# A change to a kernel

A Trainium2 kernel in raw Bass. Each change is traced through the code before it is run; then its result is given, and at the end why.

## The inputs

From the reference program:

~~~python
kernel_name = 'mk_flamingo_gated_d1_seqx_r4_28e059'
~~~

The reference program's inputs, by name, type and shape:

~~~text
x: float32 [16, 256, 512]
ctx_2048: float32 [16, 256, 512]
g_xattn: float32 [1]
g_ffn: float32 [1]
L0_xattn_time_decay: float32 [512]
L0_xattn_time_first: float32 [512]
L0_ffn_router: float32 [512, 8]
L0_ffn_w_up_gate: float32 [8, 512, 704]
L0_ffn_w_down: float32 [8, 352, 512]
L0_ffn_shared_w_up_gate: float32 [512, 2816]
L0_ffn_shared_w_down: float32 [1408, 512]
~~~

## The kernel

This version passes the check below. Parts that the changes do not touch are left out, as marked.

~~~python
from collections import namedtuple
from contextlib import ExitStack
import concourse.bass as bass
from concourse import mybir
F32, F16, U32 = mybir.dt.float32, mybir.dt.float16, mybir.dt.uint32
ALU, ACT, AX = mybir.AluOpType, mybir.ActivationFunctionType, mybir.AxisListType
P = 128
BATCH, STEPS, D = 16, 256, 512
KT = D // P
TILES = BATCH * STEPS // P
UNITS = BATCH
UT = STEPS // P
UN = UT * P
GT = 4
GROUPS = TILES // GT
NTOK = TILES * P
SEG = P + 1
E, TOPK, I, J = 8, 2, 352, 1408
CAP = -(-(NTOK * TOPK * 5) // (E * 4))
ET = CAP // P
CH = 256
EC = CAP // CH
IT = -(-I // P)
IM = [min(P, I - P * m) for m in range(IT)]
# ... lines 25 to 29 left out
WCH = 2 * KT + IT
# ... lines 31 to 33 left out
FIRST_HELD = UNITS - HELD
# ... lines 35 to 63 left out
class Unit(namedtuple("Unit", "n i")):
# ... lines 65 to 74 left out
    def fixed(self):
        return isinstance(self.n, int)
    def shift(self, d):
        return Unit(self.n, self.i + d)
    def exists(self):
        return not self.fixed or 0 <= self.v < UNITS
# ... lines 81 to 94 left out
            if o % JT == s and u.shift(-(o // JT)).exists()]
def key(u, s):
    return (u.v, s) if u.fixed else None
def build(nc, x, ctx_in, g_x, g_f, t_decay, t_first, router, w_ug, w_dn, s_ug, s_dn, out):
    es = ExitStack()
    with es:
        def sb(name, shape, dt):
            return es.enter_context(nc.sbuf_tensor(name, shape, dt))
        def pb(name, shape):
# ... lines 104 to 110 stand in the diff
        wreg = sb("wreg", [P, JT * 3 * 1024], F16)
        HW = JT * 2 * UN
        hreg = sb("hreg", [P, 3 * HW], F16)
        xT = sb("xT", [P, 2, 2, KT, UN], F16)
        srng = sb("srng", [P, 3, UN], F32)
        wkv = sb("wkv", [P, 7700], F32)
        wsp = hreg[:, 2 * HW:2 * HW + 2 * (1024 + 3 * D)].bitcast(F32)
        sU = wreg[:, 0:JT * 2048].rearrange("p (m g h k c) -> p m g h k c", m=JT, g=2, h=2, k=KT)
        sD = wreg[:, JT * 2048:JT * 3072].rearrange("p (j h c) -> p j h c", j=JT, h=2)
        hh = hreg[:, :].rearrange("p (u j h t) -> p u j h t", u=3, j=JT, h=2)
        ust = ([acc[:, (16 + 2 * m) * D:(18 + 2 * m) * D] for m in range(8)] +
               [hreg[:, HW + 2048 * r:HW + 2048 * (r + 1)].bitcast(F32) for r in range(2)] + [wsp[:, 0:1024]])
        ust = [t.rearrange("p (g k c) -> p g k c", g=2, k=KT) for t in ust]
        dst = ([acc[:, (12 + j) * D:(13 + j) * D] for j in range(4)] +
               [acc[:, (8 + j) * D:(9 + j) * D] for j in range(4)] +
               [wsp[:, 1024 + D * j:1024 + D * (j + 1)] for j in range(3)])
        at = [0]
        def carve(words):
            a = wkv[:, at[0]:at[0] + words]
            at[0] += words
            return a
        ctxb = [carve(D) for _ in range(2)]
        kbuf = carve(D)
        ek = carve(D)
        scan_in = carve(2 * KT * SEG).rearrange("p (n k s) -> p n k s", n=2, k=KT)
        scan_out = carve(2 * KT * SEG).rearrange("p (n k s) -> p n k s", n=2, k=KT)
        nd = carve(2 * D).rearrange("p (n k t) -> p n k t", n=2, k=KT)
        decay = carve(KT * SEG).rearrange("p (k s) -> p k s", k=KT)
        xln = [carve(D) for _ in range(2)]
        x16 = [carve(D).bitcast(F16) for _ in range(2)]
        assert at[0] == 7700
        UW = 2 * 2 * KT * I
        EW = UW + IT * 2 * D
        ebuf = [wkv[:, 0:EW // 2].bitcast(F16), acc[:, 0:EW // 2].bitcast(F16)]
        eU = [b[:, 0:UW].rearrange("p (g h k c) -> p g h k c", g=2, h=2, k=KT) for b in ebuf]
        eD = [b[:, UW:EW].rearrange("p (j h c) -> p j h c", j=IT, h=2) for b in ebuf]
        at[0] = EW // 2
# ... lines 148 to 154 stand in the diff
            fr[0] += words
# ... lines 156 to 162 stand in the diff
        didx = freed(E * ET).bitcast(U32)
        wslot = freed(E * ET)
        eidx = freed(4 * ET).bitcast(U32).rearrange("p (a b s) -> p a b s", a=2, b=2)
        assert fr[0] <= FIRST_HELD * UT * D
        tab_rows = srng[0:2 * KT, 1, 0:P]
        prefw = srng[:, 0, 0:2 * P].rearrange("p (m r) -> p m r", m=2)
        ident = sb("ident", [P, P], F32)
        pref = sb("pref", [P, 2, P], F16)
        iotae = sb("iotae", [P, E], F32)
# ... lines 172 to 174 left out
        rt_w = sb("rt_w", [P, 2, KT, E], F16)
# ... lines 176 to 192 left out
        ohs = sb("ohs", [P, GT, E], F16)
        ohx = sb("ohx", [P, GT + 1, E], F16)
# ... lines 195 to 200 left out
        zslot = hreg[0:E * ET // 2, 0:8 * P].bitcast(F32).rearrange("p (s n) -> p s n", n=2)
        PU = [pb(f"PU{r}", [P, 2 * UN]) for r in range(3)]
        PD = [pb(f"PD{r}", [P, 512]) for r in range(2)]
        PT = pb("PT", [P, 512])
        PR = pb("PR", [P, 512])
        PL = pb("PL", [P, 512])
        sp_waits = sem("sp_waits"); dve_waits = sem("dve_waits"); pool_waits = sem("pool_waits"); act_waits = sem("act_waits")
        tab_in = sem("tab_in"); tab_turned = sem("tab_turned")
        const_in = sem("const_in"); pmade = sem("pmade"); tabs = sem("tabs")
        exps = sem("exps"); consts = sem("consts"); rhi = sem("rhi"); rlo = sem("rlo")
        x_in = [[sem(f"x_in{p}{k}") for k in range(UT)] for p in range(2)]; v_in = [sem(f"v_in{r}") for r in range(2)]
        bn_done = [sem(f"bn{n}") for n in range(2)]; inv_done = [sem(f"inv{n}") for n in range(2)]
        k_norm = sem("k_norm"); k_turned = sem("k_turned"); v_turned = sem("v_turned"); v_used = sem("v_used")
        ek_ready = sem("ek_ready"); k2_ready = sem("k2_ready")
        d_used = sem("d_used"); scanned_d = sem("scanned_d"); summed_d = sem("summed_d"); nd_ready = sem("nd_ready")
# ... lines 216 to 222 stand in the diff
        wd_in = [sem(f"wd_in{r}") for r in range(JT)]
        wu_sc = sem("wu_sc"); wu_hi = sem("wu_hi"); wu_lo = sem("wu_lo")
        wd_sc = sem("wd_sc"); wd_hi = sem("wd_hi"); wd_lo = sem("wd_lo")
        up_ready = sem("up_ready"); silu_done = sem("silu_done"); h_ready = sem("h_ready")
        hhi_ready = sem("hhi_ready"); hlo_ready = sem("hlo_ready")
        down_ready = sem("down_ready"); down_added = sem("down_added")
        rsteps = sem("rsteps"); pos_ready = sem("pos_ready"); diff_ready = sem("diff_ready"); wexp_ready = sem("wexp_ready")
        tr_steps = sem("tr_steps")
# ... lines 231 to 238 stand in the diff
        ehhi_ready = sem("ehhi_ready"); ehlo_ready = sem("ehlo_ready")
        edown_ready = sem("edown_ready"); ostaged = sem("ostaged")
        rows_added = [sem(f"rows_added{r}") for r in range(2)]; stage_free = sem("stage_free"); moe_started = sem("moe_started")
        sums_in = sem("sums_in")
        combined = sem("combined"); out_stored = sem("out_stored")
        def acc_tile(c):
            return acc[:, bass.ds(c * D, D)]
        block = es.enter_context(nc.Block())
        x_rows, ctx_rows, out_rows = (t.rearrange("b t d -> (b t) d") for t in (x, ctx_in, out))
# ... lines 248 to 258 left out
        def _(sp):
            def wait_alone(s, v):
                sp.wait_ge(s, v)
                sp.sem_inc(sp_waits, 1)
            def load_x(u, k):
                c = u.tile(k)
                sp.dma_start(acc_tile(c), x_rows[bass.ds(c * P, P), :]).then_inc(x_in[u.par][k], 16)
            def load_ctx(c, r):
                sp.dma_start(ctxb[r], ctx_rows[bass.ds(c * P, P), :]).then_inc(v_in[r], 16)
            def load_u(m):
                for g in range(2):
                    sp.dma_start(ust[m][:, g], ug_v[:, g, m]).then_inc(wu_in[m], 16)
            def load_d(j):
                sp.dma_start(dst[j], dn_v[:, j]).then_inc(wd_in[j], 16)
            def turn_and_store(u, k):
                c = u.tile(k)
                wait_alone(xlo_ready, c + 1)
                if not (u.fixed and u.v < 2):
# ... lines 277 to 283 stand in the diff
                             acc[:, bass.ds(u.v * UT * D, UT * D)].rearrange("p (j d) -> p j d", j=UT)).then_inc(moe_started, 16)
            def unit(u, first=0):
                for s in range(first, JT):
                    if s == 1 and not (u.fixed and not 2 <= u.v < FIRST_HELD + 2):
                        start_sums(u.shift(-2))
                    for v, k in tiles_at("turn_v", u, s):
                        if v.shift(1).exists():
                            wait_alone(v_turned, v.tile(k) + 1)
                            load_ctx(v.tile(k) + 2, k)
                    for m in W_LOAD_AT.get(key(u, s), ()):
                        load_u(m)
                    for v, k in tiles_at("split_x", u, s):
                        turn_and_store(v, k)
                        if v.shift(2).exists():
                            if u.fixed and u.v in (1, 2):
                                sp.wait_ge(wd_lo, 5 if u.v == 1 and k == 0 else 6 if u.v == 1 else JT)
                                sp.wait_ge(wu_lo, JT)
# ... lines 301 to 303 left out
                    if key(u, s) == (0, 7):
                        sp.wait_ge(pmade, PMADE)
                        sp.dma_start(moe_d[NTOK - HTILES * P:NTOK + 2 * P, :].rearrange("(p a) (b c) -> p (a b) c", p=P, c=P),
# ... lines 307 to 318 left out
            with sp.Fori(*LOOP) as n:
                for i in range(2):
                    unit(Unit(n, i))
            for v in range(2 * LOOP[1], UNITS - 1):
                unit(Unit(0, v))
            def load_chunk(e, p, q):
                w = WCH * e + q
                r = (p + q) % 2
# ... lines 327 to 333 stand in the diff
                    sp.dma_start(wst[r][:, 0:I], src).then_inc(ew_in[r], 16)
                else:
# ... lines 336 to 349 stand in the diff
            sp.dma_start(sums, moe_d[held:NTOK, :].rearrange("(j p) d -> p j d", p=P)).then_inc(sums_in, 16)
            for lo in range(0, held, held // 2):
                sp.dma_start(out_rows[lo:lo + held // 2, :].rearrange("(p a) d -> p (a d)", p=P),
                             moe_d[lo:lo + held // 2, :].rearrange("(p a) d -> p (a d)", p=P)).then_inc(out_stored, 16)
            for c in range(FIRST_HELD * UT, TILES):
                sp.wait_ge(down_added, c + 1)
                sp.dma_start(out_rows[c * P:(c + 1) * P, :], acc[:, c * D:(c + 1) * D]).then_inc(out_stored, 16)
# ... lines 357 to 363 stand in the diff
            made_n = [0]
            def chain(ins):
                made_n[0] += 1
                ins.then_inc(pmade, 1)
                pool.wait_ge(pmade, made_n[0])
            chain(pool.memset(ident[:, :], 0.0))
            chain(pool.affine_select(out=ident[:, :], in_=ident[:, :], compare_op=ALU.not_equal, fill=1.0, base=0,
                                     pattern=[[-1, P]], channel_multiplier=1))
# ... lines 372 to 384 left out
            pool.iota(zslot[:, :, 0], pattern=[[1, 2 * P]], base=NTOK, channel_multiplier=0,
# ... lines 386 to 388 left out
            def wait_alone(s, v):
                pool.wait_ge(s, v)
                pool.sem_inc(pool_waits, 1)
            def inv_std(n, c):
                wait_alone(bn_done[n], 2 * c + 2)
                if not (isinstance(c, int) and c == 0):
# ... lines 395 to 401 left out
            def factors(c):
                first = isinstance(c, int) and c == 0
                if first:
# ... lines 405 to 407 left out
                if not first:
# ... lines 409 to 411 left out
                if not first:
# ... lines 413 to 422 left out
            def send_slots(r, t):
                if t == 0:
                    wait_alone(rsteps, r.end)
                for k in range(TOPK):
                    pool.indirect_dma_start(
                        out=slot_d, out_offset=bass.IndirectOffsetOnAxis(ap=sidx[:, 2 * t + k:2 * t + k + 1], axis=0),
                        in_=stw[:, k, t, :], in_offset=None).then_inc(slots_sent, 16)
            def split_up_lo(m):
                pool.wait_ge(wu_hi, m + 1)
                pool.tensor_tensor(sU[:, m, :, 1], ust[m], sU[:, m, :, 0], ALU.subtract).then_inc(wu_lo, 1)
            def split_down_lo(m):
                pool.wait_ge(wd_hi, m + 1)
                pool.tensor_tensor(sD[:, m, 1], dst[m], sD[:, m, 0], ALU.subtract).then_inc(wd_lo, 1)
            def unit(u, first=0):
                for s in range(first, JT):
# ... lines 438 to 451 left out
                    if u.par == 0 and s > 6 and not (u.fixed and (u.v < 2 or u.v == UNITS - 2)):
                        send_slots(group_route(u.half - 1), s - 7)
                    if u.fixed and u.v == UNITS - 3 and s > 8:
                        send_slots(group_route(u.half), s - 9)
                    if u.fixed and u.v == UNITS - 2 and s in (0, 2):
# ... lines 457 to 461 left out
            with pool.Fori(*LOOP) as n:
                for i in range(2):
                    unit(Unit(n, i))
            for v in range(2 * LOOP[1], UNITS - 1):
                unit(Unit(0, v))
            for r in LAST:
                for t in range(UT):
                    send_slots(r, t)
            pool.wait_ge(slots_sent, 16 * TOPK * TILES)
# ... lines 471 to 477 stand in the diff
            def take_indices(e, p):
# ... lines 479 to 491 stand in the diff
                    pool.sem_inc(stage_free, 1)
                for s in range(ET):
# ... lines 494 to 502 stand in the diff
                        in_=ostage[s % 2], in_offset=None, compute_op=ALU.add).then_inc(rows_added[s % 2], 16)
                    if s >= 1:
                        retire(s - 1)
# ... lines 506 to 512 stand in the diff
            expert(E - 2, 0)
            expert(E - 1, 1, last=True)
        @block.scalar
        def _(act):
            for n, t in enumerate((t_first, t_decay)):
                act.dma_start(tab_rows[n * KT:(n + 1) * KT, :], t.rearrange("(k c) -> k c", c=P)).then_inc(tab_in, 16)
            act.dma_start(gates[:, 0:1], g_x.partition_broadcast(P)).then_inc(const_in, 16)
            act.dma_start(gates[:, 1:2], g_f.partition_broadcast(P)).then_inc(const_in, 16)
            act.dma_start(rt_f[:, :, :], router.rearrange("(k p) e -> p k e", p=P)).then_inc(const_in, 16)
            act.wait_ge(consts, 2)
            act.activation(decay[:, :, 1], PR[:, KT:2 * KT], ACT.Exp).then_inc(exps, 1)
# ... lines 524 to 526 left out
            def wait_alone(s, v):
                act.wait_ge(s, v)
                act.sem_inc(act_waits, 1)
            def split_down_hi(m):
                act.wait_ge(wd_in[m], 16)
                act.activation(dst[m], dst[m], ACT.Copy, scale=WS).then_inc(wd_sc, 1)
                act.wait_ge(wd_sc, m + 1)
                act.activation(sD[:, m, 0], dst[m], ACT.Copy).then_inc(wd_hi, 1)
            def split_up_hi(m):
                act.wait_ge(wu_in[m], 32)
                act.activation(ust[m], ust[m], ACT.Copy, scale=WS).then_inc(wu_sc, 1)
                act.wait_ge(wu_sc, m + 1)
                act.activation(sU[:, m, :, 0], ust[m], ACT.Copy).then_inc(wu_hi, 1)
            def norm_k(c):
                if not (isinstance(c, int) and c == 0):
                    wait_alone(k_turned, c)
                wait_alone(inv_done[0], 3 * c + 3)
                act.activation(kbuf, acc_tile(c), ACT.Identity, bias=nmr[:, 0:1], scale=rstd[:, 0:1]).then_inc(k_norm, 1)
            def exp_k(c):
                act.wait_ge(k_turned, c + 1)
                if not (isinstance(c, int) and c == 0):
                    act.wait_ge(k2_ready, c)
                act.activation(ek, PT[:, :], ACT.Exp).then_inc(ek_ready, 1)
# ... lines 550 to 556 stand in the diff
                act.activation(x16[k][:, 0:D], acc_tile(c), ACT.Identity, bias=nmr[:, 1:2],
                               scale=rstd[:, 1:2]).then_inc(xhi_ready, 1)
            def gate_factors():
                act.wait_ge(const_in, 16 * 3)
                act.activation(gates[:, 2:4], gates[:, 0:2], ACT.Tanh).then_inc(exps, 1)
                act.activation(rt_w[:, 0], rt_f[:, :, :], ACT.Copy, scale=WS).then_inc(rhi, 1)
            def exp_diff(r):
                act.wait_ge(diff_ready, r.i + 1)
                act.activation(wexp[:, 1, 0:r.nt], wexp[:, 0, 0:r.nt], ACT.Exp, scale=1.0 / WS).then_inc(wexp_ready, 1)
# ... lines 566 to 573 left out
            def hidden_hi(u, m, buf):
                n = JT * u.v + m
                r = m % SP_N
                if m == 0:
                    if u.fixed and u.v == 0:
                        act.wait_ge(slots_zeroed, 16)
                    elif u.fixed and u.v == 1:
                        act.wait_ge(wu_lo, JT)
                    elif buf < 2:
# ... lines 583 to 587 left out
                act.activation(hh[:, buf, m, 0, :], srng[:, r, :], ACT.Copy).then_inc(hhi_ready, 1)
            def buf_of(u):
                return 2 if u.fixed and u.v == UNITS - 1 else u.par
            def unit(u, first=0, also=None):
                for s in range(first, JT):
# ... lines 593 to 600 left out
                    if u.fixed and u.v >= UNITS - 2:
                        if s == (6 if u.v == UNITS - 2 else 2):
                            exp_diff(LAST[u.par])
                    elif u.par == 1 and s == 7 and not (u.fixed and u.v < 0):
# ... lines 605 to 609 left out
                    if not (u.fixed and u.v < 0):
                        if s > 0:
                            hidden_hi(u, s - 1, buf_of(u))
                        elif not (u.fixed and u.v == 0):
# ... lines 614 to 620 left out
            with act.Fori(*LOOP) as n:
                for i in range(2):
                    unit(Unit(n, i))
            for v in range(2 * LOOP[1], UNITS - 1):
                unit(Unit(0, v))
            def weights_hi(e, p, q, half):
                r = (p + q) % 2
                act.wait_ge(ew_in[r], 16 * (WCH * half + (WCH * p + q) // 2 + 1))
                if q < 2 * KT:
                    act.activation(eU[p][:, q % 2, 0, q // 2], wst[r][:, 0:I], ACT.Copy, scale=WS).then_inc(ew_hi, 1)
# ... lines 631 to 645 stand in the diff
                r = (p + j + m) % 2
                M = IM[m]
                act.wait_ge(eup_ready, n + 1)
                if not (isinstance(e, int) and n < 2):
                    act.wait_ge(ehlo_ready, n - 1)
                act.activation(esr[r][0:M, :], PU[r][0:M, 0:CH], ACT.Silu, scale=1.0 / WS).then_inc(esilu_done, 1)
                act.wait_ge(eh_ready, n + 1)
                act.activation(eh[0:M, (p + j) % 2, m, 0, :], esr[r][0:M, :], ACT.Copy).then_inc(ehhi_ready, 1)
            def stage_out(e, p, j):
                cc = EC * e + j
                for t in range(2):
                    act.wait_ge(edown_ready, 2 * cc + t + 1)
                    act.wait_ge(stage_free, 2 * cc + t + 1)
                    act.activation(ostage[t], PD[t][:, :], ACT.Copy, scale=wslot[:, bass.ds(2 * cc + t, 1)]).then_inc(ostaged, 1)
            def expert(e, p, half, last=False):
                for j in range(EC):
                    for m in range(IT):
                        q = IT * j + m
                        if not last and q < WCH:
                            weights_hi(e + 1, 1 - p, q, half + p)
                        if j + 1 < EC:
# ... lines 667 to 683 stand in the diff
            expert(E - 2, 0, E // 2 - 1)
            expert(E - 1, 1, E // 2 - 1, last=True)
        @block.tensor
        def _(pe):
            def turn(dst, src):
                for kt in range(KT):
                    mm = pe.transpose(dst[:, kt * P:(kt + 1) * P], src[:, kt * P:(kt + 1) * P], ident[:, :])
                return mm
            def turn_k(u, k):
# ... lines 693 to 696 left out
                elif k == 1:
                    pe.wait_ge(ek_ready, 1)
                turn(PT, kbuf).then_inc(k_turned, 1)
            def turn_v(u, k):
# ... lines 701 to 706 left out
                turn(PR, ctxb[k]).then_inc(v_turned, 1)
            def turn_y(u, k):
                c = u.tile(k)
                pe.wait_ge(y_done, c + 1)
                if u.fixed and u.v == UNITS - 1 and k == 1:
# ... lines 712 to 714 left out
                turn(PT, nd[:, 0].rearrange("p k t -> p (k t)")).then_inc(y_turned, 1)
            def logits(u, k):
                c = u.tile(k)
                pe.wait_ge(x_turned[k], 16 * (u.v + 1))
                if isinstance(c, int) and c == 0:
# ... lines 720 to 722 left out
                if k == 1 and u.fixed and u.v == UNITS - 1:
                    pe.wait_ge(rsteps, LAST[0].base + LAST[0].pre + 1)
                elif k == 1 and u.par == 0 and not (u.fixed and u.v == 0):
                    r = group_route(u.half - 1)
                    pe.wait_ge(rsteps, r.base + r.pre + 1)
                for hl in range(2):
                    for kt in range(KT):
                        mm = pe.matmul(PL[:, 0:2 * E], xT[:, u.par, hl, kt, k * P:(k + 1) * P], rt_w[:, :, kt, :],
                                       start=(hl == 0 and kt == 0), stop=(hl == 1 and kt == KT - 1))
                mm.then_inc(logits_ready, 1)
# ... lines 733 to 737 left out
            def up_pair(u, m, attend):
# ... lines 739 to 749 left out
                for gu in range(2):
                    for kt in range(KT):
                        for a, b in ((0, 0), (0, 1), (1, 0)):
                            if done == 9:
                                attend()
                            mm = pe.matmul(PU[r][:, gu * UN:(gu + 1) * UN], sU[:, m, gu, a, kt, :], xT[:, u.par, b, kt, :],
                                           start=(kt == 0 and a + b == 0), stop=(kt == KT - 1 and a == 1))
                            done += 1
                mm.then_inc(up_ready, 1)
            def down_block(u, j):
                if u.fixed and u.v == 0:
                    pe.wait_ge(wd_lo, j + 1)
                elif j == 0:
                    pe.wait_ge(down_added, UT * u.v)
                pe.wait_ge(hlo_ready, JT * u.v + j + 1)
                for t in range(UT):
                    for a, b in ((0, 0), (0, 1), (1, 0)):
                        mm = pe.matmul(PD[t][:, :], hh[:, u.par, j, a, t * P:(t + 1) * P], sD[:, j, b, :],
                                       start=(j == 0 and a + b == 0), stop=(j == JT - 1 and a == 1))
                    if j == JT - 1:
                        mm.then_inc(down_ready, 1)
            def unit(u, first=0):
                for s in range(first, JT):
                    for v, k in tiles_at("turn_k", u, s):
                        turn_k(v, k)
                    def attend():
# ... lines 776 to 781 left out
                        if u.fixed and u.v >= UNITS - 2:
                            if s == (7 if u.v == UNITS - 2 else 2):
                                positions(LAST[u.par], TILES - 1 + u.par)
                        elif u.par == 1 and s == 7 and not (u.fixed and u.v < 0):
# ... lines 786 to 793 left out
                            down_block(u.shift(-1), s)
            pe.wait_ge(pmade, PMADE)
            pe.wait_ge(tab_in, 32)
            pe.transpose(PR[:, 0:2 * KT], tab_rows, ident[0:2 * KT, 0:2 * KT]).then_inc(tab_turned, 1)
            unit(Unit(0, -2), 1)
            for v in range(-1, 2):
                unit(Unit(0, v))
            with pe.Fori(*LOOP) as n:
                for i in range(2):
# ... lines 803 to 824 stand in the diff
                    M = IM[m]
                    if not (isinstance(e, int) and n < 2):
                        pe.wait_ge(eh_ready, n - 1)
                    else:
                        pe.wait_ge(h_ready, JT * UNITS)
                    for gu in range(2):
                        for kt in range(KT):
                            for a, b in ((0, 0), (0, 1), (1, 0)):
                                mm = pe.matmul(PU[r][0:M, gu * CH:(gu + 1) * CH], eU[p][:, gu, a, kt, m * P:m * P + M],
                                               xgT[:, (p + j) % 2, b, kt, :],
                                               start=(kt == 0 and a + b == 0), stop=(kt == KT - 1 and a == 1))
                    mm.then_inc(eup_ready, 1)
            def down_chunk(e, p, j):
                cc = EC * e + j
                pe.wait_ge(ehlo_ready, IT * (cc + 1))
                for t in range(2):
                    if j > 0:
                        pe.wait_ge(ostaged, 2 * cc)
                    for m in range(IT):
                        M = IM[m]
                        for a, b in ((0, 0), (0, 1), (1, 0)):
                            mm = pe.matmul(PD[t][:, :], eh[0:M, (p + j) % 2, m, a, t * P:(t + 1) * P],
                                           eD[p][0:M, m, b, :],
                                           start=(m == 0 and a + b == 0), stop=(m == IT - 1 and a == 1))
                    mm.then_inc(edown_ready, 1)
            def expert(e, p, last=False):
                for j in range(EC):
                    if j + 1 < EC:
# ... lines 853 to 862 stand in the diff
                if u == UNITS - 1:
                    pe.wait_ge(down_added, UT * (u - 2) + t + 1)
                buf = 2 if u == UNITS - 1 else u % 2
                pe.wait_ge(hlo_ready, JT * (u + 1))
                for j in range(JT):
                    for a, b in ((0, 0), (0, 1), (1, 0)):
                        mm = pe.matmul(PX[:, :], hh[:, buf, j, a, t * P:(t + 1) * P], sD[:, j, b, :],
                                       start=(j == 0 and a + b == 0), stop=(j == JT - 1 and a == 1))
                mm.then_inc(down_ready, 1)
            pe.wait_ge(slots_back, 16)
            pe.wait_ge(v_used, TILES)
            for n in range(2):
                pe.transpose(PR[:, n * E * ET:(n + 1) * E * ET], tokt[:, :, n],
# ... lines 876 to 891 stand in the diff
                for t in range(UT):
                    held_down(u, t)
        @block.vector
        def _(dve):
            def wait_alone(s, v):
                dve.wait_ge(s, v)
                dve.sem_inc(dve_waits, 1)
            def decay_table():
# ... lines 900 to 906 left out
            def gate_table():
# ... lines 908 to 910 left out
                dve.scalar_tensor_tensor(out=rt_w[:, 1], in0=rt_f[:, :, :], scalar=WS, in1=rt_w[:, 0],
                                         op0=ALU.mult, op1=ALU.subtract).then_inc(rlo, 1)
                dve.wait_ge(tabs, TABS)
            dve.wait_ge(tab_turned, 1)
            dve.tensor_scalar(e12[:, 1, :], PR[:, 0:KT], 0.0, None, ALU.min).then_inc(consts, 1)
            dve.tensor_scalar(e12[:, 0, :], PR[:, 0:KT], 0.0, -1.0, ALU.max, ALU.mult).then_inc(consts, 1)
            def stats(c, n):
                if not (isinstance(c, int) and c == 0):
# ... lines 919 to 925 left out
            def den(u, k):
                c = u.tile(k)
                v = PR[:, :].rearrange("p (k t) -> p k t", k=KT)
# ... lines 929 to 946 left out
            def num(u, k):
                c = u.tile(k)
                v = PR[:, :].rearrange("p (k t) -> p k t", k=KT)
# ... lines 950 to 959 left out
            def add_y(c):
                dve.wait_ge(y_turned, c + 1)
                dve.scalar_tensor_tensor(out=acc_tile(c), in0=PT[:, :], scalar=gates[:, 2:3], in1=acc_tile(c),
# ... lines 963 to 965 left out
            def split_x(u, k):
# ... lines 967 to 969 left out
                dve.tensor_tensor(x16[k][:, D:2 * D], xln[k], x16[k][:, 0:D], ALU.subtract).then_inc(xlo_ready, 1)
            def choose_experts(c):
# ... lines 972 to 978 left out
                dve.tensor_copy(topv[:, bass.ds(2 * c, 2)], top8[:, 0:2]).then_inc(top_steps, 1)
                dve.tensor_copy(topi[:, bass.ds(2 * c, 2)], top8i[:, 0:2]).then_inc(top_steps, 1)
# ... lines 981 to 986 left out
            def hidden_lo(u, m, buf):
# ... lines 988 to 990 left out
                dve.tensor_tensor(hh[:, buf, m, 1, :], srng[:, r, :], hh[:, buf, m, 0, :], ALU.subtract).then_inc(hlo_ready, 1)
# ... lines 992 to 1001 left out
            def chosen(t, r):
                return t[:, bass.ds(2 * r.c0, 2 * r.nt)].rearrange("p (t n) -> p n t", n=2)
            def route_choices(r):
                wait_alone(top_steps, 4 * (r.c0 + r.nt))
                vg, tg, nt = chosen(topv, r), chosen(topi, r), r.nt
                dve.tensor_tensor(wexp[:, 0, 0:nt], vg[:, 1], vg[:, 0], ALU.subtract).then_inc(diff_ready, 1)
# ... lines 1008 to 1027 left out
            def address_slots(r):
                nt, pre = r.nt, r.pre
                rows = rowid[:, bass.ds(r.c0, nt)]
                if not (isinstance(r.i, int) and r.i == 0):
                    wait_alone(slots_sent, 16 * TOPK * r.c0)
                for k in range(TOPK):
                    dve.tensor_copy(stw[:, k, 0:nt, 0], rows).then_inc(tr_steps, 1)
                    dve.tensor_scalar(trash[:, k, 0:nt], rows, float(TRASH + NTOK * k), None, ALU.add).then_inc(tr_steps, 1)
# ... lines 1036 to 1040 left out
                tstep(r, 8, dve.tensor_tensor(sl, sl, tr, ALU.subtract))
# ... lines 1042 to 1048 left out
            def buf_of(u):
                return 2 if u.fixed and u.v == UNITS - 1 else u.par
            def unit(u, first=0, also=None):
                for s in range(first, JT):
# ... lines 1053 to 1084 left out
                    if u.fixed and u.v >= UNITS - 2:
                        if s == (5 if u.v == UNITS - 2 else 1):
                            route_choices(LAST[u.par])
                        if s == (8 if u.v == UNITS - 2 else 2):
                            route_slots(LAST[u.par])
                    elif u.par == 1 and not (u.fixed and u.v < 0):
                        if s == 6:
                            route_choices(group_route(u.half))
                        if s == 8:
                            take_positions(group_route(u.half))
                            if u.fixed and u.v == UNITS - 3:
                                count_slots(group_route(u.half))
                                address_slots(group_route(u.half))
                    elif not (u.fixed and u.v < 2):
# ... lines 1099 to 1107 left out
            with dve.Fori(*LOOP) as n:
                for i in range(2):
                    unit(Unit(n, i))
            for v in range(2 * LOOP[1], UNITS - 1):
                unit(Unit(0, v))
            def weights_lo(e, p, q):
                w = WCH * e + q
                r = (p + q) % 2
                dve.wait_ge(ew_hi, w + 1)
                if q < 2 * KT:
                    dve.scalar_tensor_tensor(out=eU[p][:, q % 2, 1, q // 2], in0=wst[r][:, 0:I], scalar=WS,
                                             in1=eU[p][:, q % 2, 0, q // 2], op0=ALU.mult, op1=ALU.subtract).then_inc(ew_lo, 1)
                else:
# ... lines 1121 to 1133 stand in the diff
                M = IM[m]
                dve.wait_ge(esilu_done, n + 1)
                dve.scalar_tensor_tensor(out=esr[r][0:M, :], in0=PU[r][0:M, CH:2 * CH], scalar=HS / WS,
                                         in1=esr[r][0:M, :], op0=ALU.mult, op1=ALU.mult).then_inc(eh_ready, 1)
                dve.wait_ge(ehhi_ready, n + 1)
                dve.tensor_tensor(eh[0:M, (p + j) % 2, m, 1, :], esr[r][0:M, :], eh[0:M, (p + j) % 2, m, 0, :],
                                  ALU.subtract).then_inc(ehlo_ready, 1)
            def expert(e, p, last=False):
                for j in range(EC):
                    for m in range(IT):
                        q = IT * j + m
                        if not last and q < WCH:
                            weights_lo(e + 1, 1 - p, q)
                        if j + 1 < EC:
# ... lines 1148 to 1157 stand in the diff
            hidden_lo(end, JT - 2, 2)
            hidden_lo(end, JT - 1, 2)
            dve.wait_ge(slots_turned, 2)
            dve.wait_ge(moe_started, 16 * MOE_PARTS)
# ... lines 1162 to 1171 stand in the diff
            expert(E - 2, 0)
            expert(E - 1, 1, last=True)
            dve.wait_ge(sums_in, 16)
            for t in range(HTILES):
                c = FIRST_HELD * UT + t
                dve.tensor_tensor(acc_tile(c), sums[:, t], acc_tile(c), ALU.add).then_inc(combined, 1)
            dve.wait_ge(combined, HTILES)
            for c in range(FIRST_HELD * UT, TILES):
                add_down(c, c % UT, (PD, (PT, PR))[c // UT % 2])
_INS = ["x", "ctx_2048", "g_xattn", "g_ffn", "L0_xattn_time_decay", "L0_xattn_time_first", "L0_ffn_router",
        "L0_ffn_w_up_gate", "L0_ffn_w_down", "L0_ffn_shared_w_up_gate", "L0_ffn_shared_w_down"]
def kernel(**inputs):
# ... lines 1184 to 1188 left out
    for name in _INS:
        a = np.ascontiguousarray(inputs[name])
        arrays[f"in_{name}"] = a
        args.append(nc.dram_tensor(f"in_{name}", a.shape, mybir.dt.from_np(a.dtype), kind="ExternalInput").ap())
    args.append(nc.dram_tensor("out_0", (BATCH, STEPS, D), F32, kind="ExternalOutput").ap())
    build(nc, *args)
    return run(nc, [arrays], core_ids=[0]).results[0]["out_0"]
~~~

## The check

Each version is built for the chip and then run in the instruction-level simulator with its race detector on. The run must end, and the outputs must be finite and agree with the reference within bounds. A version can fail by a data race, a semaphore race, a deadlock, NaN or inf, wrong values, a read of memory that it has not written, or a refusal by the build. The simulator fills memory that was never written with NaN and refuses most reads of bytes that still belong to an earlier tile. The race detector takes semaphore waits and drains, with what follows from them, as order. Queue order serves between TensorE's matmuls and transposes, except in the row-tile case below; on another engine it does not order a compute instruction's write after an earlier compute instruction's read, whatever the distance. It also counts as data races, when nothing orders them, two engines on one PSUM bank and 32-partition quadrant, reads included; two matmuls from different row tiles of one tiling mode into one bank and quadrant; and two Pool instructions in which different Q7 cores both read or both write the same 16 partitions, the cores being counted from each operand's start partition. A wait on an engine's compute instruction covers its earlier compute instructions. Most reads of SBUF or PSUM bytes last written under another tensor's name are refused, padding included.

## Change 1, to the kernel above

~~~diff
--- before.py
+++ after.py
@@ -104,7 +104,7 @@
             return es.enter_context(nc.psum_tensor(name, shape, F32))
         def sem(name):
             return es.enter_context(nc.semaphore(name))
-        xln_d = nc.dram_tensor("xln_d", (NTOK, D), F32, kind="Internal").ap()
+        xhl_d = nc.dram_tensor("xhl_d", (NTOK, 2 * D), F16, kind="Internal").ap()
         moe_d = nc.dram_tensor("moe_d", (NTOK + 2 * P, D), F32, kind="Internal").ap()
         slot_d = nc.dram_tensor("slot_d", (TRASH + TOPK * NTOK, 2), F32, kind="Internal").ap()
         acc = sb("acc", [P, TILES * D], F32)
@@ -148,7 +148,7 @@
         wst = [carve(D) for _ in range(2)]
         tokt = wkv[0:E * ET, at[0]:at[0] + 2 * P].rearrange("p (s n) -> p s n", n=2)
         eh = carve(2 * IT * CH).bitcast(F16).rearrange("p (r j h t) -> p r j h t", r=2, j=IT, h=2)
-        xg1 = carve(D)
+        xg2 = carve(D).bitcast(F16)
         fr = [EW // 2]
         def freed(words):
             a = acc[:, fr[0]:fr[0] + words]
@@ -156,7 +156,8 @@
             return a
         ostage = [freed(D) for _ in range(2)]
         xgT = freed(2 * KT * CH * 2 // 2).bitcast(F16).rearrange("p (r h k t) -> p r h k t", r=2, h=2, k=KT)
-        xg = [xg1, freed(D)]
+        xg = [xT[:, 0].rearrange("p h k t -> p (h k t)")[:, 2 * D * r:2 * D * (r + 1)] for r in range(2)]
+        xg += [xg2, freed(D).bitcast(F16)]
         esr = [freed(CH) for _ in range(2)]
         sums = freed(HTILES * D).rearrange("p (j c) -> p j c", j=HTILES)
         gidx = freed(E * ET).bitcast(U32)
@@ -216,7 +217,7 @@
         carried = sem("carried"); scanned = sem("scanned"); summed = sem("summed")
         rcp_done = sem("rcp_done"); y_done = sem("y_done"); y_turned = sem("y_turned"); x2_done = sem("x2_done")
         xln_ready = sem("xln_ready"); xhi_ready = sem("xhi_ready"); xlo_ready = sem("xlo_ready")
-        xln_stored = [sem(f"xln_stored{r}") for r in range(2)]
+        xhl_stored = [sem(f"xhl_stored{r}") for r in range(2)]
         x_turned = [sem(f"x_turned{r}") for r in range(2)]
         logits_ready = sem("logits_ready"); logits_taken = sem("logits_taken"); top_steps = sem("top_steps")
         wu_in = [sem(f"wu_in{r}") for r in range(JT)]
@@ -231,8 +232,8 @@
         slots_zeroed = sem("slots_zeroed"); zeros_made = sem("zeros_made"); slots_sent = sem("slots_sent")
         slots_back = sem("slots_back"); slots_turned = sem("slots_turned"); gidx_ready = sem("gidx_ready")
         eidx_ready = sem("eidx_ready")
-        gathered = [sem(f"gathered{r}") for r in range(2)]
-        xg_turned = sem("xg_turned"); xg_hi = sem("xg_hi"); xg_lo = sem("xg_lo")
+        gathered = [sem(f"gathered{r}") for r in range(4)]
+        xg_turned = [sem(f"xg_turned{r}") for r in range(2)]
         ew_in = [sem(f"ew_in{r}") for r in range(2)]
         ew_hi = sem("ew_hi"); ew_lo = sem("ew_lo")
         eup_ready = sem("eup_ready"); esilu_done = sem("esilu_done"); eh_ready = sem("eh_ready")
@@ -277,7 +278,7 @@
                     wait_alone(up_ready, JT * (u.v - 1))
                 sp.dma_start_transpose(
                     xT[:, u.par, :, :, k * P:(k + 1) * P].rearrange("p h k t -> p (h k) t"), x16[k]).then_inc(x_turned[k], 16)
-                sp.dma_start(xln_d[bass.ds(c * P, P), :], xln[k]).then_inc(xln_stored[k], 16)
+                sp.dma_start(xhl_d[bass.ds(c * P, P), :], x16[k]).then_inc(xhl_stored[k], 16)
             def start_sums(u):
                 wait_alone(down_added, UT * u.v + UT)
                 sp.dma_start(moe_d[bass.ds(u.v * UN, UN), :].rearrange("(j p) d -> p j d", p=P),
@@ -327,7 +328,7 @@
                 if isinstance(e, int) and w < 2:
                     sp.wait_ge(xlo_ready, TILES)
                 else:
-                    sp.wait_ge(ew_lo, w - 1)
+                    wait_alone(ew_lo, w - 1)
                 if q < 2 * KT:
                     k, g = q // 2, q % 2
                     src = w_ug[bass.ds(e, 1), k * P:(k + 1) * P, g * I:(g + 1) * I].rearrange("e k c -> (e k) c")
@@ -336,14 +337,33 @@
                     j = q - 2 * KT
                     src = w_dn[bass.ds(e, 1), j * P:j * P + IM[j], :].rearrange("e k c -> (e k) c")
                     sp.dma_start(wst[r][0:IM[j], :], src).then_inc(ew_in[r], 16)
+            def turn_slots(e, p, j):
+                cc = EC * e + j
+                for t in range(2):
+                    r = (2 * (EC * p + j) + t) % 4
+                    wait_alone(gathered[r], 16 * (EC * (e - p) // 2 + (2 * (EC * p + j) + t) // 4 + 1))
+                    if not (isinstance(e, int) and cc < 2):
+                        wait_alone(eup_ready, IT * (cc - 1))
+                    sp.dma_start_transpose(
+                        xgT[:, (p + j) % 2, :, :, t * P:(t + 1) * P].rearrange("p h k t -> p (h k) t"), xg[r]).then_inc(xg_turned[t], 16)
+            def expert(e, p, last=False):
+                for j in range(EC):
+                    if j + 2 < EC:
+                        turn_slots(e, p, j + 2)
+                    elif not last:
+                        turn_slots(e + 1, 1 - p, j + 2 - EC)
+                    for q in range(IT * j, min(IT * (j + 1), WCH)):
+                        if not last:
+                            load_chunk(e + 1, 1 - p, q)
             for q in range(WCH):
                 load_chunk(0, 0, q)
-            for q in range(WCH):
-                load_chunk(1, 1, q)
-            with sp.Fori(1, E // 2) as i:
-                for p in range(2):
-                    for q in range(WCH):
-                        load_chunk(2 * i + p, p, q)
+            turn_slots(0, 0, 0)
+            turn_slots(0, 0, 1)
+            with sp.Fori(0, E // 2 - 1) as i:
+                expert(2 * i, 0)
+                expert(2 * i + 1, 1)
+            expert(E - 2, 0)
+            expert(E - 1, 1, last=True)
             for r in range(2):
                 sp.wait_ge(rows_added[r], 16 * E * ET // 2)
             held = FIRST_HELD * UN
@@ -357,7 +377,7 @@
             sp.wait_ge(out_stored, 16 * (2 + HTILES))
             sp.wait_ge(moe_started, 16 * MOE_PARTS)
             for r in range(2):
-                sp.wait_ge(xln_stored[r], 16 * UNITS)
+                sp.wait_ge(xhl_stored[r], 16 * UNITS)
             sp.wait_ge(slots_sent, 16 * TOPK * TILES)
         @block.gpsimd
         def _(pool):
@@ -471,7 +491,7 @@
             pool.dma_start(tokt, slot_d[0:E * CAP, :].rearrange("(a b) o -> a b o", b=P)).then_inc(slots_back, 16)
             pool.wait_ge(gidx_ready, 3)
             for r in range(2):
-                pool.wait_ge(xln_stored[r], 16 * UNITS)
+                pool.wait_ge(xhl_stored[r], 16 * UNITS)
                 pool.wait_ge(x_turned[r], 16 * UNITS)
             pool.wait_ge(moe_started, 16 * MOE_PARTS)
             pool.sem_inc(stage_free, 2)
@@ -479,13 +499,14 @@
                 pool.tensor_copy(eidx[:, p, 0, :], gidx[:, bass.ds(ET * e, ET)]).then_inc(eidx_ready, 1)
                 pool.tensor_copy(eidx[:, p, 1, :], didx[:, bass.ds(ET * e, ET)]).then_inc(eidx_ready, 1)
                 wait_alone(eidx_ready, 2 * e + 2)
-            AHEAD = 6
-            def gather_rows(e, p, s, first):
-                if not first:
-                    wait_alone(xg_turned, ET * e + s - 1)
+            AHEAD = 8
+            def gather_rows(e, p, s):
+                if not (isinstance(e, int) and ET * e + s < 4):
+                    wait_alone(xg_turned[s % 2], 16 * (EC * e + (s - 4) // 2 + 1))
+                r = (ET * p + s) % 4
                 pool.indirect_dma_start(
-                    out=xg[s % 2], out_offset=None, in_=xln_d,
-                    in_offset=bass.IndirectOffsetOnAxis(ap=eidx[:, p, 0, s:s + 1], axis=0)).then_inc(gathered[s % 2], 16)
+                    out=xg[r], out_offset=None, in_=xhl_d,
+                    in_offset=bass.IndirectOffsetOnAxis(ap=eidx[:, p, 0, s:s + 1], axis=0)).then_inc(gathered[r], 16)
             def expert(e, p, last=False):
                 def retire(s):
                     wait_alone(rows_added[s % 2], 16 * (ET // 2 * e + s // 2 + 1))
@@ -494,9 +515,9 @@
                     if s == ET - AHEAD and not last:
                         take_indices(e + 1, 1 - p)
                     if s + AHEAD < ET:
-                        gather_rows(e, p, s + AHEAD, False)
+                        gather_rows(e, p, s + AHEAD)
                     elif not last:
-                        gather_rows(e + 1, 1 - p, s + AHEAD - ET, False)
+                        gather_rows(e + 1, 1 - p, s + AHEAD - ET)
                     wait_alone(ostaged, ET * e + s + 1)
                     pool.indirect_dma_start(
                         out=moe_d, out_offset=bass.IndirectOffsetOnAxis(ap=eidx[:, p, 1, s:s + 1], axis=0),
@@ -506,7 +527,7 @@
                 retire(ET - 1)
             take_indices(0, 0)
             for s in range(AHEAD):
-                gather_rows(0, 0, s, s < 2)
+                gather_rows(0, 0, s)
             with pool.Fori(0, E // 2 - 1) as i:
                 expert(2 * i, 0)
                 expert(2 * i + 1, 1)
@@ -550,7 +571,8 @@
             def norm_x2(u, k):
                 c = u.tile(k)
                 if not (u.fixed and u.v == 0):
-                    wait_alone(xln_stored[k], 16 * u.v)
+                    wait_alone(xlo_ready, c - 1)
+                    wait_alone(xhl_stored[k], 16 * u.v)
                     wait_alone(x_turned[k], 16 * u.v)
                 wait_alone(inv_done[1], 3 * c + 3)
                 act.activation(xln[k], acc_tile(c), ACT.Identity, bias=nmr[:, 1:2], scale=rstd[:, 1:2]).then_inc(xln_ready, 1)
@@ -631,15 +653,6 @@
                 else:
                     j = q - 2 * KT
                     act.activation(eD[p][0:IM[j], j, 0], wst[r][0:IM[j], :], ACT.Copy, scale=WS).then_inc(ew_hi, 1)
-            def gather_hi(e, p, j):
-                cc = EC * e + j
-                for t in range(2):
-                    act.wait_ge(xg_turned, 2 * cc + t + 1)
-                    if not (isinstance(e, int) and cc < 2):
-                        act.wait_ge(eup_ready, IT * (cc - 1))
-                    T = (PT, PR)[t]
-                    act.activation(xgT[:, (p + j) % 2, 0, :, t * P:(t + 1) * P],
-                                   T[:, :].rearrange("p (k t) -> p k t", k=KT), ACT.Copy).then_inc(xg_hi, 1)
             def expert_hidden(e, p, j, m):
                 cc = EC * e + j
                 n = IT * cc + m
@@ -667,17 +680,11 @@
                             expert_hidden(e, p, j + 1, m)
                         elif not last:
                             expert_hidden(e + 1, 1 - p, 0, m)
-                    if j + 2 < EC:
-                        gather_hi(e, p, j + 2)
-                    elif not last:
-                        gather_hi(e + 1, 1 - p, j + 2 - EC)
                     stage_out(e, p, j)
             unit(Unit(0, UNITS - 1), 0, lambda q: weights_hi(0, 0, q, 0))
             hidden_hi(Unit(0, UNITS - 1), JT - 1, 2)
-            gather_hi(0, 0, 0)
             for m in range(IT):
                 expert_hidden(0, 0, 0, m)
-            gather_hi(0, 0, 1)
             with act.Fori(0, E // 2 - 1) as i:
                 expert(2 * i, 0, i)
                 expert(2 * i + 1, 1, i)
@@ -803,22 +810,12 @@
                     unit(Unit(n, i))
             for v in range(2 * LOOP[1], UNITS):
                 unit(Unit(0, v))
-            def turn_slots(e, p, j):
-                cc = EC * e + j
-                for t in range(2):
-                    s = 2 * j + t
-                    pe.wait_ge(gathered[t], 16 * cc + 16)
-                    if not isinstance(e, int) or cc > 0:
-                        pe.wait_ge(xg_lo, 2 * cc)
-                    T = (PT, PR)[t]
-                    for kt in range(KT):
-                        mm = pe.transpose(T[:, kt * P:(kt + 1) * P], xg[s % 2][:, kt * P:(kt + 1) * P], ident[:, :])
-                    mm.then_inc(xg_turned, 1)
             def up_chunk(e, p, j):
                 cc = EC * e + j
                 if j == 0:
                     pe.wait_ge(ew_lo, WCH * (e + 1))
-                pe.wait_ge(xg_lo, 2 * cc + 2)
+                for t in range(2):
+                    pe.wait_ge(xg_turned[t], 16 * (cc + 1))
                 for m in range(IT):
                     n = IT * cc + m
                     r = (p + j + m) % 2
@@ -853,10 +850,6 @@
                         up_chunk(e, p, j + 1)
                     elif not last:
                         up_chunk(e + 1, 1 - p, 0)
-                    if j + 2 < EC:
-                        turn_slots(e, p, j + 2)
-                    elif not last:
-                        turn_slots(e + 1, 1 - p, j + 2 - EC)
                     down_chunk(e, p, j)
             def held_down(u, t):
                 PX = (PD, (PT, PR))[u % 2][t]
@@ -876,16 +869,13 @@
                              ident[0:E * ET, 0:E * ET]).then_inc(slots_turned, 1)
             pe.wait_ge(x2_done, TILES)
             pe.wait_ge(gidx_ready, 3)
-            turn_slots(0, 0, 0)
             pe.wait_ge(down_added, FIRST_HELD * UT)
             up_chunk(0, 0, 0)
-            turn_slots(0, 0, 1)
             with pe.Fori(0, E // 2 - 1) as i:
                 expert(2 * i, 0)
                 expert(2 * i + 1, 1)
             expert(E - 2, 0)
             expert(E - 1, 1, last=True)
-            pe.wait_ge(xg_lo, ET * E)
             for u in range(FIRST_HELD, UNITS):
                 if u % 2 == 0:
                     pe.wait_ge(ostaged, ET * E)
@@ -1121,13 +1111,6 @@
                     j = q - 2 * KT
                     dve.scalar_tensor_tensor(out=eD[p][0:IM[j], j, 1], in0=wst[r][0:IM[j], :], scalar=WS,
                                              in1=eD[p][0:IM[j], j, 0], op0=ALU.mult, op1=ALU.subtract).then_inc(ew_lo, 1)
-            def gather_lo(e, p, j):
-                for t in range(2):
-                    dve.wait_ge(xg_hi, 2 * (EC * e + j) + t + 1)
-                    T = (PT, PR)[t]
-                    dve.tensor_tensor(xgT[:, (p + j) % 2, 1, :, t * P:(t + 1) * P],
-                                      T[:, :].rearrange("p (k t) -> p k t", k=KT),
-                                      xgT[:, (p + j) % 2, 0, :, t * P:(t + 1) * P], ALU.subtract).then_inc(xg_lo, 1)
             def expert_hidden(e, p, j, m):
                 n = IT * (EC * e + j) + m
                 r = (p + j + m) % 2
@@ -1148,10 +1131,6 @@
                             expert_hidden(e, p, j + 1, m)
                         elif not last:
                             expert_hidden(e + 1, 1 - p, 0, m)
-                    if j + 2 < EC:
-                        gather_lo(e, p, j + 2)
-                    elif not last:
-                        gather_lo(e + 1, 1 - p, j + 2 - EC)
             unit(Unit(0, UNITS - 1), 0, lambda q: weights_lo(0, 0, q))
             end = Unit(0, UNITS - 1)
             hidden(end, JT - 1)
@@ -1162,10 +1141,8 @@
             dve.tensor_scalar(gidx[:, :], PR[:, 0:E * ET], float(NTOK - 1), None, ALU.min).then_inc(gidx_ready, 1)
             dve.tensor_copy(didx[:, :], PR[:, 0:E * ET]).then_inc(gidx_ready, 1)
             dve.tensor_scalar(wslot[:, :], PR[:, E * ET:2 * E * ET], gates[:, 0:1], None, ALU.mult).then_inc(gidx_ready, 1)
-            gather_lo(0, 0, 0)
             for m in range(IT):
                 expert_hidden(0, 0, 0, m)
-            gather_lo(0, 0, 1)
             with dve.Fori(0, E // 2 - 1) as i:
                 expert(2 * i, 0)
                 expert(2 * i + 1, 1)
~~~

### Trace

1. The diff, hunk by hunk.
   - DRAM `xln_d` (F32, D) becomes `xhl_d` (F16, 2*D).
   - `xg1` becomes `xg2`, an F16 view of the same carve. `xg` becomes four slots: two in `xT[:, 0]`, `xg2`, and one freed piece of `acc`.
   - `xln_stored` becomes `xhl_stored`. `gathered` goes from 2 to 4. `xg_turned` becomes 2 semaphores, and `xg_hi` and `xg_lo` go.
   - SP stores `x16[k]`. `load_chunk` uses `wait_alone`. SP gains `turn_slots` and an expert loop, and the chunks of expert 1 move into it.
   - Pool: `AHEAD` 8, new slot and wait formulas.
   - ACT: `norm_x2` gains an `xlo_ready` wait, and `gather_hi` goes.
   - PE: `turn_slots` goes, and `up_chunk` waits on `xg_turned[t]`.
   - DVE: `gather_lo` goes.

2. Constants: TILES=32, UNITS=16, CAP=1280, ET=10, EC=5, IT=3, WCH=11. One row of `x16[k]` is 1024 F16, which fits `xhl_d` (2*512). The high half is in 0:512 and the low half in 512:1024. `xT` is filled by transposing the same layout, so the h and k order of `xgT` agrees.

3. Do the new slots fit? `xT[:, 0]` holds 2*4*256 = 2048 F16, cut into 0:1024 and 1024:2048. `xg2` takes wkv words 4352+1024+1536 = 6912 to 7424, below 7700. The last slot is acc words 7424 to 7936, where the old `freed(D)` was. All start at multiples of 32 bytes. The transpose is 2-byte, 128 partitions, issued from SP, with an SBUF destination. Its operands are legal.

4. Is `xT[:, 0]` still read when Pool gathers into it? Unit 14's up matmuls and logits read it. Pool waits `gidx_ready` 3, which DVE raises after its `hidden(end, ...)` and `hidden_lo(end, JT - 1, 2)` for unit 15. Those follow up matmuls that PE issued after unit 14's. That wait closes the question.

5. `xg2` overlaps `x16[0]` (6676 to 7188) and `x16[1]` (7188 to 7700). Their DMA readers are the transpose and the store. Pool waits for both `xhl_stored[r]` and `x_turned[r]` at 16 * UNITS, so these reads have ended. The acc pieces, `xgT` included, lie behind `moe_started`.

6. `norm_x2` at tile c rewrites `xln[k]`, last read by DVE's `split_x` of tile c-2. `xlo_ready >= c - 1` covers tiles 0 to c-2. `x16[k]` is guarded by the store and transpose waits.

7. Gather counts. Pool uses r = (10p+s)%4 and SP uses x = 2*(5p+j)+t, r = x%4. Each pair of experts gives each r five gathers, so the SP wait is 16*(5(e-p)/2 + x//4 + 1).
   - x=0: 16 on `gathered[0]`. x=4: 32. Expert 1, j=0, t=0: x=10, r=2, 16*3=48, the third gather in slot 2 after s=2 and s=6.
   - Gather s waits until s-4 is transposed, and that transpose waited for its gather. So each `gathered[r]` has one DMA in flight.

8. Pool's wait: s=4 needs `xg_turned[0]` 16, s=6 needs 32, s=8 needs 48. Expert 1, s=0 needs 16*(5-2+1)=64, the transposes of chunks 0 to 3. Slot reuse has the right count, provided that the count means what it claims.

9. Can it lock? SP issues chunks 0 and 1, and PE's `up_chunk(0,0,0)` raises `eup_ready` to 3. SP then passes `turn_slots(0,0,2)` and loads w=11 to 13 on `ew_lo` 10 to 12. ACT needs those before chunk 1's hidden rows, and they are issued first. Chunk 3 needs `eup_ready` 6, from `up_chunk(0,0,1)`, which needs chunk 1's transposes and early hidden steps. Pool at s=2 needs chunk 3's transposes, still ahead of its scatter of s=2, and no cycle comes back from there. The last expert skips further loads and gathers. No deadlock is seen.

10. `take_indices(e+1)` moves to s=2 and overwrites the parity used by expert e-1, whose last scatter was retired by `retire(ET - 1)`. Its gathers were consumed earlier.

11. Does `xg_turned[t] >= 16*(cc+1)` prove that chunk cc has landed? The increments are SP's `dma_start_transpose(...).then_inc(xg_turned[t], 16)`, one per chunk on each t.
    - Chunk 0, t=0: SP waits `gathered[0] >= 16` and issues, adding 16 to `xg_turned[0]`.
    - Chunk 1, t=0: SP waits `gathered[2] >= 16`. Gather s=2 has no `xg_turned` wait, because `ET * e + s < 4`. There is no `eup_ready` wait either, since cc=1<2. SP issues, adding another 16 to the same semaphore.
    - Nothing between the two waits for `xg_turned[0]` to reach 16.

12. So both transposes may be in flight together while PE waits `xg_turned[0] >= 16` for `up_chunk(0,0,0)`. The Trainium skill's DMA page states that completion is not FIFO per issuing engine, that a DMA's 16 comes from up to 16 engines finishing independently, and that two in-flight DMAs sharing a semaphore can meet the earlier threshold by mixed increments. Issue order on SP is no cure.

13. Is this only at the start? For a middle chunk cc, gather s=2cc+t waited for `xg_turned` 16*(cc-1), chunks 0 to cc-2. The SP wait `eup_ready >= IT*(cc-1)` proves `up_chunk` through cc-2, again not transpose cc-1. Chunk 5 (expert 1, j=0) may fly beside chunk 4, while PE waits 80. The last chunk, 39, stands likewise beside 38. The pattern recurs throughout.

14. Who else relies on it? Pool's gather s=4 waits `xg_turned[0] >= 16` before overwriting `xg[0]`. If chunk 1's increments help to meet that, chunk 0's transpose may still be reading `xg[0]`. Data ordering fails with the semaphore ordering.

15. Do other shared semaphores share the fault? `ew_in[r]` has chunk w-2 consumed through `ew_lo` w-1. `rows_added` is retired before reuse. `xhl_stored[k]` and `x_turned[k]` are observed in `norm_x2` before the next increments. Only `xg_turned` has two outstanding DMAs with an intermediate wait.

16. PE's removed `xg_lo` waits also protected PT and PR between turns, but the expert phase no longer uses those banks until `held_down`. There, lines printed show waits on `ostaged`. DVE's read of PR for `gidx` precedes `gidx_ready`, which PE awaits.

17. Weighing: slots, counts, space and progress hold. The fault is the intermediate wait on `xg_turned[0]` at 16, which chunk 0's and chunk 1's transposes can both meet with no ordering between them. It exists as soon as the first two chunks are turned. The dependent data race follows from it and ranks second. The forecast is a semaphore race.

Verdict before the run: it fails with a semaphore race (chance of passing: 14 in 100).

### Result

The version failed with a semaphore race.

~~~text
SemaphoreRace: Pool (I-1766) waits for semaphore $201 xg_turned0 >= 16, which can be met by SP (I-466) (incremented it to 16) and also by SP (I-472) (incremented it to 32): on hardware the wait may pass after either.
~~~

## Trying a fix

Steps 11 to 14 found this: the message's Pool wait is the `xg_turned0 >= 16` of gather s=4, and SP's I-466 and I-472 are likely the t=0 transposes of chunks 0 and 1. Each of the four slots needs its own count, for SP, Pool and PE alike.

~~~diff
--- before.py
+++ after.py
@@ -234,5 +234,5 @@
         eidx_ready = sem("eidx_ready")
         gathered = [sem(f"gathered{r}") for r in range(4)]
-        xg_turned = [sem(f"xg_turned{r}") for r in range(2)]
+        xg_turned = [sem(f"xg_turned{r}") for r in range(4)]
         ew_in = [sem(f"ew_in{r}") for r in range(2)]
         ew_hi = sem("ew_hi"); ew_lo = sem("ew_lo")
@@ -346,5 +346,5 @@
                         wait_alone(eup_ready, IT * (cc - 1))
                     sp.dma_start_transpose(
-                        xgT[:, (p + j) % 2, :, :, t * P:(t + 1) * P].rearrange("p h k t -> p (h k) t"), xg[r]).then_inc(xg_turned[t], 16)
+                        xgT[:, (p + j) % 2, :, :, t * P:(t + 1) * P].rearrange("p h k t -> p (h k) t"), xg[r]).then_inc(xg_turned[r], 16)
             def expert(e, p, last=False):
                 for j in range(EC):
@@ -502,7 +502,7 @@
             AHEAD = 8
             def gather_rows(e, p, s):
+                r = (ET * p + s) % 4
                 if not (isinstance(e, int) and ET * e + s < 4):
-                    wait_alone(xg_turned[s % 2], 16 * (EC * e + (s - 4) // 2 + 1))
-                r = (ET * p + s) % 4
+                    wait_alone(xg_turned[r], 8 * EC * (e - p) + 16 * ((ET * p + s) // 4))
                 pool.indirect_dma_start(
                     out=xg[r], out_offset=None, in_=xhl_d,
@@ -816,5 +816,5 @@
                     pe.wait_ge(ew_lo, WCH * (e + 1))
                 for t in range(2):
-                    pe.wait_ge(xg_turned[t], 16 * (cc + 1))
+                    pe.wait_ge(xg_turned[2 * ((p + j) % 2) + t], 8 * EC * (e - p) + 16 * ((EC * p + j) // 2 + 1))
                 for m in range(IT):
                     n = IT * cc + m
~~~

SP turns a slot again only after `gathered[r]`, whose gather followed Pool's wait on the same `xg_turned[r]`, and after `eup_ready` of the chunk two back, which followed PE's wait. So no later increment can meet an earlier wait. Expert 1, s=0 waits for 32 on slot 2, set by gathers 2 and 6. The risks are a miscount at an expert boundary, two more semaphores, and a data race in the reused buffers that the first fault hid. Passing is likely. Chance of passing: 77 in 100.

The patched version passed the check.

The pass confirms the four counts, the index arithmetic at the expert boundaries and the space for two more semaphores, all in the build and the simulator and not run on a chip. The patch cures the fault: each slot's next transpose follows its last observed count. It gives up nothing of the change, and the transposes of neighbouring chunks may still overlap. "Each of the four slots needs its own count" is too strong, since an SP wait for the earlier count before the next transpose would also serve, at the cost of that overlap. The 32 that expert 1, s=0 waits for on slot 2 is raised by SP's transposes of the rows from gathers 2 and 6, not by the gathers themselves.

## Why change 1 failed

The rule is in the Trainium skill's DMA page: while two DMAs in flight share a semaphore, a wait below their full sum does not show that the earlier one has landed. In the kernel before the change, `xg_turned` was raised by PE transposes through `mm.then_inc(xg_turned, 1)`, which complete in program order. The counts in the message settle which transposes it names: the first two increments of `xg_turned[0]`, to 16 and to 32, are those of chunks 0 and 1 with t=0, and among Pool's waits only gather s=4 waits there for 16.

By the same page a chip can be harmed too: a mixed count of 16 may let Pool overwrite `xg[0]` while it is still being read, or PE read an unfinished `xgT`.

The trace in hindsight. The forecast before the run was right. Step 11 decided it, and step 14 names the Pool wait that the message reports; step 12 names PE's equal wait.

Step 16 is false where it covers PT and PR with "lines printed show waits on `ostaged`". That wait stands under `if u % 2 == 0`, where `PX` is a PD bank, and `stage_out` reads PD alone. PT and PR serve odd u, and the printed waits there are `hlo_ready` and, for u=15 only, `down_added`.

Steps 7 and 8 recount correctly, but step 7's single gather in flight depended on the faulty semaphore. The second fault, step 14's overwrite of `xg[0]`, is absent from the patched version. Its pass settles the doubts on slots, capacity and deadlock for the build and the simulator.

To carry over. When a transfer moves from an in-order engine to DMA while keeping one counting semaphore, check for each wait that counts only some of the transfers that every transfer it does not count is issued after that wait, or after the full count of the transfers it does count was observed elsewhere.
